# A change to a kernel

A Trainium2 kernel in raw Bass. Each change is traced through the code before it is run; then its result is given, and at the end why.

## The inputs

From the reference program:

~~~python
kernel_name = 'mk_xattn_ffn_d2_seqx_r4_2155e6'
~~~

The reference program's inputs, by name, type and shape:

~~~text
x: float32 [8, 256, 256]
ctx_1024: float32 [8, 256, 256]
mask_Bx1x1xS2_ff0: float32 [8, 1, 1, 256]
L0_xattn_cq_w: float32 [256, 256]
L0_xattn_cq_b: float32 [256]
L0_xattn_ck_w: float32 [256, 256]
L0_xattn_ck_b: float32 [256]
L0_xattn_cv_w: float32 [256, 256]
L0_xattn_cv_b: float32 [256]
L0_xattn_co_w: float32 [256, 256]
L0_xattn_co_b: float32 [256]
L0_xattn_co_g: float32 [256]
L0_xattn_co_be: float32 [256]
L0_xattn_sq_w: float32 [256, 256]
L0_xattn_sq_b: float32 [256]
L0_xattn_sk_w: float32 [256, 256]
L0_xattn_sk_b: float32 [256]
L0_xattn_sv_w: float32 [256, 256]
L0_xattn_sv_b: float32 [256]
L0_xattn_so_w: float32 [256, 256]
L0_xattn_so_b: float32 [256]
L0_xattn_so_g: float32 [256]
L0_xattn_so_be: float32 [256]
L0_xattn_fi_w: float32 [256, 1024]
L0_xattn_fi_b: float32 [1024]
L0_xattn_fo_w: float32 [1024, 256]
L0_xattn_fo_b: float32 [256]
L0_xattn_fo_g: float32 [256]
L0_xattn_fo_be: float32 [256]
L0_ffn_router_w: float32 [8, 256]
L0_ffn_router_b: float32 [8]
L0_ffn_experts_inter: float32 [7, 256, 1024]
L0_ffn_experts_out: float32 [7, 1024, 256]
L1_xattn_W_q: float32 [256, 256]
L1_xattn_b_q: float32 [256]
L1_xattn_W_k: float32 [256, 256]
L1_xattn_b_k: float32 [256]
L1_xattn_W_v: float32 [256, 256]
L1_xattn_b_v: float32 [256]
L1_xattn_W_o: float32 [256, 256]
L1_xattn_b_o: float32 [256]
L1_ffn_w_router: float32 [256]
L1_ffn_W1: float32 [256, 1024]
L1_ffn_b1: float32 [1024]
L1_ffn_W2: float32 [1024, 256]
L1_ffn_b2: float32 [256]
~~~

## The kernel

This version passes the check below. Parts that the changes do not touch are left out, as marked.

~~~python
from contextlib import ExitStack
import concourse.bass as bass
import numpy as np
from concourse import mybir
F32 = mybir.dt.float32
F32R = mybir.dt.float32r
U32 = mybir.dt.uint32
ACT = mybir.ActivationFunctionType
ALU = mybir.AluOpType
AX = mybir.AxisListType
P = 128
B, S, D, H = 8, 256, 256, 16
DH = D // H
NT = B * S // P
TB = S // P
KD = D // P
HG = H // 2
F = 1024
KF = F // P
NE = 7
CAP = B * S // 8
K_SELECT = S // 2
EPS = 1e-5
QSCALE = float(1.0 / np.sqrt(DH))
MASK_ROW = 3 * DH
MAX_ROW = MASK_ROW + 2
SROWS = MASK_ROW + 2
NA = 2 * B
NSET = 3
STEP, F_STEP, E_STEP, M_STEP = 8, 6, 7, 5
T_F0 = STEP * (NA + 1) + 6.5
T_E0 = T_F0 + F_STEP * (B - 1) + 23.5
T_C0 = T_E0 + E_STEP * NE + 21
T_M0 = T_C0 + STEP * (B - 1) + 18.5
(R_CV, R_CO, R_CG, R_CBE, R_SV, R_SO, R_SG, R_SBE, R_FO, R_FG, R_FBE) = range(11)
(R_LV, R_LO, R_B2, R_RT) = range(4)
SEMS = '''x_ld0 x_ld1 w_ld0 w_ld1 w_ld2 w_ld3 wraw_ld0 wraw_ld1 w_lo_s rowsF_ld rowsC_ld small_ld rowsA_ld mw_ld mask_in mask_out zero_out
    ctx_ld ctx_hi_s x_ld2 mask_ld0 mask_ld1 mask_ld2 stk_k0 stk_k1 stk_k2 stk_q0 stk_q1 stk_q2 stk_m0 stk_m1 stk_m2
    ident_s zeros_s init_d init_p vext_s cols_s mask_s w0_hi w0_lo rw_done consts_s
    xn_var xn_ready h_ready ctx_ready hT_ps hT_hi_s hT_ready q_ps q_hi_s q_split k_ps k_hi_s k_split v_ps v_ready
    s_ps s_max mT_ps m_row st_ps exp_done pv_ps o_ev oT_ps o_norm aT_ps aT_hi_s aT_ready op_ps res_s ln_var resb_ready
    fT_ps fT_hi_s fT_ready fc1_ps gelu hid_hi hid_ready fc2_ps fres_s f_var f_sc f_nrm f_norm x_add f_var2 f_sc2 fh_ready
    lT_ps lT_hi_s lT_ready log_ps lg_done rt_e rt_exp rt_m cum_ps rt_idx scat
    ew_ld0 ew_ld1 ew_ld2 ew_ld3 xe_ld0 xe_ld1 xT_ps xT_s efc1_ps erelu efc2_ps y_ready st_y0 st_y1 kst_one
    gat_ld0 gat_ld1 gat_ld2 gat_ld3 comb_a comb_s xh_s score_s spread_s srow_ps onehot sel_ps selT_s ohT_ps ohT_s sig_t
    mfc1_ps mgelu mfc2_ps proc_s upd_ps x_out st_out dchain pchain'''.split()
class Chain:
    def __init__(self, eng, sem):
        self.eng, self.sem, self.n = eng, sem, 0
    def __call__(self, ins):
        self.n += 1
        ins.then_inc(self.sem, 1)
        self.eng.wait_ge(self.sem, self.n)
def side_by_side(*programs):
    waiting = [(next(p), n, p) for n, p in enumerate(programs)]
    while waiting:
        step, n, p = min(waiting, key=lambda w: w[:2])
        waiting.remove((step, n, p))
        try:
            waiting.append((next(p), n, p))
        except StopIteration:
            pass
def build(nc, x, ctxT, mask, wA, colA, rowA, fi, fo, fib, rw, rb, ein, eout, wC, colC, rowC, w1, w2, b1, out):
    moe_in = nc.dram_tensor("moe_in", [NE * CAP, D], F32, kind="Internal").ap()
    moe_out = nc.dram_tensor("moe_out", [NE * CAP + 1, D], F32, kind="Internal").ap()
    mask_dram = nc.dram_tensor("mask_dram", [B + 1, 2, HG, S], F32, kind="Internal").ap()
# ... lines 67 to 73 left out
    with scope[0] as root:
# ... lines 75 to 83 left out
        probs = [sb(f"prob{r}", [P, 2, TB, S]) for r in range(4)]
        hT_hi, hT_lo = sb("hT_hi", [P, KD, S], F32R), sb("hT_lo", [P, KD, S], F32R)
        c_hi = [sb(f"c_hi{i}", [P, KD, S], F32R) for i in range(2)]
        c_lo = [sb(f"c_lo{i}", [P, KD, S], F32R) for i in range(2)]
        aT_hi, aT_lo = sb("aT_hi", [P, KD, S], F32R), sb("aT_lo", [P, KD, S], F32R)
        oext = sb("oext", [P, 4, S])
        attn = sb("attn", [P, TB, D])
        res = sb("res", [P, TB, D])
        nmax = [sb(f"nmax{i}", [P, TB, 2, HG]) for i in range(2)]
        m_hi = sb("m_hi", [H, S], F32R)
# ... lines 94 to 102 left out
        cols = sb("cols", [P, 6, KD])
# ... lines 104 to 106 left out
        zeros = sb("zeros", [P, D])
        ctx_raw = sb("ctx_raw", [P, KD, S])
        wraw = [sb(f"wraw{i}", [P, 512]) for i in range(2)]
        rw_raw = sb("rw_raw", [P, KD, 8])
        tri, ones = zeros[:, 0:P], zeros[:, P:2 * P]
# ... lines 112 to 129 left out
        KS = [P, HG, S]
        *stacks, q_parts, k_parts, w1_hi, w1_lo, fi_hi, fi_lo = overlay(
            [(f"{which}st{j}", KS, F32R) for j in range(NSET) for which in "kq"]
            + [("q_parts", [P, 2, 2, S], F32R), ("k_parts", [P, 2, 2, S], F32R),
# ... lines 134 to 141 left out
        _, oh, ohT, proc, selT, cmp, spread, mg = overlay(
            [("fill_m", [P, 14336])]
            + [("oh", [P, TB, P]), ("ohT", [P, TB, P]), ("proc", [P, D]), ("selT", [P, KD, P]), ("cmp", [P, 2, S]), ("spread", [P, TB, P]),
# ... lines 145 to 150 left out
        sm = {k: sem(k) for k in SEMS}
# ... lines 152 to 155 left out
        def pe_project_T(pe, dst, w, src):
            for m in range(KD):
                for k in range(KD):
                    last = mm3(pe, dst[:, m * S:(m + 1) * S],
# ... lines 160 to 167 left out
        def pe_transpose(pe, dst, src):
            for k in range(KD):
                for t in range(TB):
                    last = pe.transpose(dst[:, k * S + t * P:k * S + (t + 1) * P], src[:, t, k * P:(k + 1) * P], ident[:])
# ... lines 172 to 180 left out
        ITEMS = range(3 * B)
# ... lines 182 to 199 left out
        def kv_start(n):
            return T_E0 + (n - NA + 5) * E_STEP if n in (NA, NA + 1) else start_of(n)
# ... lines 202 to 237 left out
        def e_hidden(e):
            return [probs[2 * (e % 2) + i][:].rearrange("p i t s -> p (i t s)") for i in range(2)]
        def e_out(e):
            return PV_PS if e % 2 == 0 else G[2]
        def mod_start(i):
            return T_M0 + M_STEP * i
        RT = dict(wts=0, rank=128, rmask=256, tmp=384, valid=512, slotx=640, gt=768, eq=1280, pick=1792, part=1920)
        with nc.Block() as block:
            @block.sync
            def _(sp):
                def setup():
                    yield -100
                    sp.dma_start(xres[:, 0:TB, :], x_t[:, 0:TB, :]).then_inc(sm["x_ld0"], 16)
                    yield -98
# ... lines 252 to 263 stand in the diff
                    sp.dma_start(xres[:, 4 * TB:NT, :], x_t[:, 4 * TB:NT, :]).then_inc(sm["x_ld2"], 16)
                    sp.dma_start(fibc[:], fib).then_inc(sm["small_ld"], 16)
                    sp.dma_start(rbr[:], rb.to_broadcast([P, 8])).then_inc(sm["small_ld"], 16)
                    sp.dma_start(rw_raw[:], rw.rearrange("(k p) n -> p k n", p=P)).then_inc(sm["small_ld"], 16)
                    sp.dma_start(b1c[:], b1).then_inc(sm["small_ld"], 16)
                    yield 44
                    sp.wait_ge(sm["zeros_s"], 1)
                    for i in range(NE * CAP // P):
                        sp.dma_start(moe_in[i * P:(i + 1) * P, :], zeros[:]).then_inc(sm["zero_out"], 16)
                    sp.dma_start(moe_out[NE * CAP:NE * CAP + 1, :], zeros[0:1, :]).then_inc(sm["zero_out"], 16)
                    yield STEP * B + 32
                    sp.wait_ge(sm["h_ready"], B)
                    sp.dma_start(rows[:, R_CO:R_CBE + 1, :], rowA[R_FO:R_FBE + 1].unsqueeze(0).to_broadcast([P, 3, D])).then_inc(sm["rowsF_ld"], 16)
                    yield T_F0 + 8
                    sp.wait_ge(sm["h_ready"], NA)
                    sp.dma_start(rows[:, R_SV:R_SBE + 1, :], rowC.unsqueeze(0).to_broadcast([P, 4, D])).then_inc(sm["rowsC_ld"], 16)
                    yield T_E0 + 2
                    sp.wait_ge(sm["fc1_ps"], KF // 2 * B)
                    sp.dma_start(m1w[:], w1.rearrange("(k p) n -> p k n", p=P)).then_inc(sm["mw_ld"], 16)
                    sp.dma_start(m2w[:], w2.rearrange("(k p) n -> p k n", p=P)).then_inc(sm["mw_ld"], 16)
                def weights():
                    for i in range(NCHUNK):
                        yield T_CHUNK[i] - (8 if i < 12 else 3)
                        if i >= 2:
                            sp.wait_ge(sm["w_lo_s"], i - 1)
# ... lines 289 to 291 left out
                def context(n):
                    yield kv_start(n) - 20 if n else -99
# ... lines 294 to 296 left out
                    sp.dma_start(ctx_raw[:], ctxT[n % B].rearrange("(k p) s -> p k s", p=P)).then_inc(sm["ctx_ld"], 16)
                def stack(n, which):
                    j = n % NSET
                    dst = qst[j] if which == "q" else kst[j]
                    for s in range(2):
                        for c in range(3):
                            sp.dma_start(dst[64 * s + DH * c:64 * s + DH * (c + 1), :, :].bitcast(F32), PARTS[which][c][:, s, :].bitcast(F32)).then_inc(sm[f"stk_{which}{j}"], 16)
                def stack_k(n):
                    j = n % NSET
                    yield kv_start(n) - 5 if n else -9
                    if n >= NA + NSET or NSET <= n < NA:
                        sp.wait_ge(sm["st_ps"], HG * (n - NSET + 1))
                    elif n >= NA:
                        sp.wait_ge(sm["kst_one"], n - NA + 1)
                    elif n:
                        sp.wait_ge(sm["init_p"], 2 * n)
# ... lines 313 to 319 stand in the diff
                    sp.wait_ge(sm["k_split"], n + 1)
                    stack(n, "k")
                def stack_q(n):
                    j, t0 = n % NSET, start_of(n)
                    yield t0 - 6.5
                    sp.wait_ge(sm["q_split"], n + 1)
                    if n >= NA + NSET or NSET <= n < NA:
                        sp.wait_ge(sm["st_ps"], HG * (n - NSET + 1))
                    elif n >= NA:
                        sp.wait_ge(sm["kst_one"], n - NA + 1)
                    elif n:
                        sp.wait_ge(sm["init_p"], 2 * n)
                    else:
                        sp.wait_ge(sm["init_d"], 2)
                    stack(n, "q")
                    yield t0 + 9.3
                    sp.wait_ge(sm["m_row"], n + 1)
                    for s in range(2):
                        r = 64 * s + max_row(n)
                        sp.dma_start(qst[j][r:r + 1, :, :].bitcast(F32), m_hi[HG * s:HG * (s + 1), :].bitcast(F32)).then_inc(sm[f"stk_m{j}"], 16)
                def expert_weights(e):
                    yield (T_F0 + 2, T_F0 + 10, ffn_start(6) + 6, ffn_start(7) + 6, *(expert_start(k) + 7.5 for k in (0, 1, 4)))[e]
                    if e == 0:
                        sp.wait_ge(sm["st_ps"], HG * NA)
# ... lines 344 to 368 left out
                side_by_side(setup(), weights(), *(context(n) for n in ITEMS if layer(n) != SELF),
                             *(stack_k(n) for n in ITEMS), *(stack_q(n) for n in ITEMS),
# ... lines 371 to 373 left out
                sp.wait_ge(sm["zero_out"], 16 * (NE * CAP // P + 1))
            @block.tensor
            def _(pe):
                def source(n):
                    return (hT_hi, hT_lo) if layer(n) == SELF else (c_hi[n % 2], c_lo[n % 2])
                def queries(n):
                    t0 = start_of(n)
                    yield t0 - 12
                    if n == 0:
                        pe.wait_ge(sm["ident_s"], 2)
                    if n == NA:
                        pe.wait_ge(sm["k_split"], n + 2)
                    elif n in (1, NA + 1):
                        pe.wait_ge(sm["q_split"], n)
                    elif n:
                        pe.wait_ge(sm["k_split"], n)
                    if layer(n) == SELF:
                        pe.wait_ge(sm["h_ready"], n - B + 1)
                    else:
                        pe.wait_ge(sm["xn_ready"], n + 1 if n < B else n - B + 1)
                    pe_transpose(pe, G[0], hb(n)).then_inc(sm["hT_ps"], 1)
                    yield t0 - 10
                    pe.wait_ge(sm["hT_ready"], n + 1)
                    if n == 0:
                        pe.wait_ge(sm["w0_lo"], 2)
                    elif n == B:
                        pe.wait_ge(sm["w_lo_s"], 4)
                    pe_project_T(pe, G[0], W[layer(n)][0], (hT_hi, hT_lo)).then_inc(sm["q_ps"], 1)
                def keys_values(n):
                    t0, r = kv_start(n), n - first_of(n)
# ... lines 404 to 406 left out
                    elif n == NA + 1:
                        pe.wait_ge(sm["k_split"], n)
# ... lines 409 to 414 left out
                    elif n == NA:
                        pe.wait_ge(sm["w_lo_s"], NCHUNK)
# ... lines 417 to 428 left out
                def attention(n):
                    j, t0, last_item = n % NSET, start_of(n), end_of(n)
                    for p in range(HG):
# ... lines 432 to 439 left out
                        elif n != first_of(n) or p == HG:
                            pe.wait_ge(sm["s_max"], HG * n + p)
                        elif p >= 2:
                            pe.wait_ge(sm["s_max"], HG * n + p - 1)
                        for t in range(TB):
                            for s in range(2):
                                a, b = 64 * s, 64 * s + srows(n)
                                last = pe.matmul(score_pair(n, p)[:, 512 * s + S * t:512 * s + S * (t + 1)], qst[j][a:b, p, t * P:(t + 1) * P],
# ... lines 448 to 450 left out
                    pe.wait_ge(sm["s_max"], HG * (n + 1))
                    pe.wait_ge(sm["q_split"], min(n + 3, last_item))
                    if n >= last_item - 2:
                        if n == NA - 1:
                            pe.wait_ge(sm["fT_ready"], 1)
                        else:
                            pe.wait_ge(sm["k_split"], last_item)
# ... lines 458 to 460 left out
                    for p in range(HG):
# ... lines 462 to 464 left out
                        if n or p:
                            pe.wait_ge(sm["exp_done"], HG * n + p)
                        for t in range(TB):
                            for s in range(2):
                                a, b = 64 * s, 64 * s + max_row(n) + 1
                                last = pe.matmul(T_PS[:, 512 * s + S * t:512 * s + S * (t + 1)], kst[j][a:b, p, t * P:(t + 1) * P],
# ... lines 471 to 492 left out
                def pv(n, u):
                    yield start_of(n) + (13.6, 15.3, 18.2, 19.2)[u]
                    pe.wait_ge(sm["exp_done"], HG * n + 2 * u + 2)
# ... lines 496 to 501 left out
                    half_bank = PV_PS[:, S * (u % 2):S * (u % 2 + 1)]
                    for t in range(TB):
                        for i in range(4):
                            p, s = 2 * u + i // 2, i % 2
                            last = pe.matmul(half_bank[32 * i:32 * i + 32, :], vext[n % NSET][:, t, s * HG + p, :],
# ... lines 507 to 509 left out
                def ffn(f):
# ... lines 511 to 519 left out
                    for i, pair in enumerate((S_PS, T_PS)):
# ... lines 521 to 525 left out
                        elif i == 0:
                            pe.wait_ge(sm["w_lo_s"], 8)
                            pe.wait_ge(sm["s_max"], HG * NA)
                        else:
                            pe.wait_ge(sm["exp_done"], HG * NA)
                        for m in range(4 * i, 4 * i + 4):
                            for k in range(KD):
                                last = mm3(pe, pair[:, (m % 4) * S:(m % 4 + 1) * S], [v[:, k, m * P:(m + 1) * P] for v in (fi_hi, fi_lo)],
# ... lines 534 to 536 left out
                    for t in range(TB):
                        for k in range(KF):
                            yield t0 + 3.1 + 1.5 * t
                            if t == 0 and k % 4 == 0:
                                pe.wait_ge(sm["hid_ready"], 2 * f + k // 4 + 1)
                                if k == 0 and f == 0:
                                    pe.wait_ge(sm["w_lo_s"], 12)
# ... lines 544 to 569 left out
                def route(g):
# ... lines 571 to 580 left out
                    pe.matmul(G[2][:, 0:n].rearrange("p (t e) -> p t e", e=8), ones, msum[:].unsqueeze(1).to_broadcast([P, b - a, 8]),
                              start=False, stop=True).then_inc(sm["cum_ps"], 1)
                def expert(e):
# ... lines 584 to 594 left out
                    for i, pair in enumerate((S_PS, T_PS)):
# ... lines 596 to 603 left out
                        for m in range(4 * i, 4 * i + 4):
                            for k in range(KD):
                                last = pe.matmul(pair[:, (m % 4) * S:(m % 4 + 1) * S], win[:, k, m * P:(m + 1) * P], xT[:, k, :],
                                                 start=(k == 0), stop=(k == KD - 1))
                        last.then_inc(sm["efc1_ps"], 1)
                    for t in range(TB):
                        for k in range(KF):
# ... lines 611 to 619 left out
                            last = pe.matmul(dst[:, t * D:(t + 1) * D], hidden[k // 4][:, (k % 4) * S + t * P:(k % 4) * S + (t + 1) * P],
                                             wout[:, k, :], start=(k == 0), stop=(k == KF - 1))
                    last.then_inc(sm["efc2_ps"], 1)
                def mod(i):
# ... lines 624 to 637 left out
                    else:
                        pe.wait_ge(sm["s_max"], HG * 3 * B)
# ... lines 640 to 650 left out
                    if i == 0:
                        pe.wait_ge(sm["mw_ld"], 32)
                        pe.wait_ge(sm["exp_done"], HG * 3 * B)
# ... lines 654 to 673 left out
                        last = pe.matmul(PV_PS[:, t * D:(t + 1) * D], ohT[:, t, :], proc[:], start=True, stop=True)
                    last.then_inc(sm["upd_ps"], 1)
                side_by_side(*(queries(n) for n in ITEMS), *(keys_values(n) for n in ITEMS), *(attention(n) for n in ITEMS),
                             *(ffn(f) for f in range(B)), *(route(g) for g in range(len(GROUPS))), *(expert(e) for e in range(NE)),
                             *(mod(i) for i in range(B)))
            @block.scalar
            def _(act):
                def setup():
                    yield -100
                    act.dma_start(mrow, mask).then_inc(sm["mask_in"], 16)
                    yield -96
                    act.wait_ge(sm["ctx_ld"], 16)
                    act.activation(c_hi[0][:], ctx_raw[:], ACT.Copy).then_inc(sm["ctx_hi_s"], 1)
                    for i, at in ((1, -95), (0, -94), (2, -60), (3, -30)):
                        yield at
# ... lines 689 to 698 stand in the diff
                    part, col, bank = (q_parts, 2 * layer(n), G[0]) if which == "q" else (k_parts, 2 * layer(n) + 1, k_bank(n))
                    yield at
                    if n == 0 and which == "k":
                        act.wait_ge(sm["cols_s"], 35)
                    if n == NA and which == "k":
                        act.wait_ge(sm["rt_idx"], len(GROUPS))
                    act.wait_ge(sm[f"{which}_ps"], n + 1)
                    if n:
                        act.wait_ge(sm[f"stk_{which}{(n - 1) % NSET}"], 96 * used(n - 1))
                    for m in range(KD):
                        last = act.activation(part[:, 0, m, :], bank[:, m * S:(m + 1) * S], ACT.Identity, bias=cols[:, col, m:m + 1])
                    last.then_inc(sm[f"{which}_hi_s"], 1)
                def queries(n):
                    t0 = start_of(n)
                    yield t0 - 11.6
                    act.wait_ge(sm["hT_ps"], n + 1)
                    act.activation(flat(hT_hi[:]), G[0], ACT.Copy).then_inc(sm["hT_hi_s"], 1)
                    yield from high(n, "q", t0 - 9.4)
                def attention(n):
                    t0 = start_of(n)
                    for p in range(HG):
                        yield t0 + 11.6 + p
                        act.wait_ge(sm["st_ps"], HG * n + p + 1)
                        if n == NA and p < 4:
                            act.wait_ge(sm["efc2_ps"], NE)
                        if HG * n + p >= 4:
                            act.wait_ge(sm["pv_ps"], (HG * n + p - 4) // 2 + 1)
# ... lines 726 to 732 left out
                def evacuate(n, u):
# ... lines 734 to 737 left out
                    act.activation(oext[:, u, :], PV_PS[:, S * (u % 2):S * (u % 2 + 1)], ACT.Copy).then_inc(sm["o_ev"], 1)
# ... lines 739 to 742 left out
                def ffn(f):
# ... lines 744 to 748 left out
                    for m in range(KF):
# ... lines 750 to 752 left out
                        if m == 0 and f == 0:
                            act.wait_ge(sm["small_ld"], 80)
# ... lines 755 to 758 left out
                        act.activation(g[m // 4][:, (m % 4) * S:(m % 4 + 1) * S], (S_PS, T_PS)[m // 4][:, (m % 4) * S:(m % 4 + 1) * S], ACT.Gelu,
# ... lines 760 to 813 left out
                side_by_side(setup(), mask_rows(), *(queries(n) for n in ITEMS), *(high(n, "k", kv_start(n) - 6.4 if n else -14.5) for n in ITEMS), *(attention(n) for n in ITEMS),
# ... lines 815 to 817 left out
            def _(gp):
                ch = Chain(gp, sm["pchain"])
                def setup():
                    yield -100
                    gp.memset(half[:], -0.5).then_inc(sm["ident_s"], 1)
                    ch(gp.memset(ident[:], 0.0))
                    gp.affine_select(out=ident[:], in_=ident[:], compare_op=ALU.not_equal, fill=1.0, base=0,
                                     pattern=[[-1, P]], channel_multiplier=1).then_inc(sm["ident_s"], 1)
                    gp.memset(zeros[:], 0.0).then_inc(sm["zeros_s"], 1)
                    gp.memset(qst[0][:].bitcast(F32), 1.0).then_inc(sm["init_d"], 1)
                    for j in range(NSET):
                        yield -14 + 8 * j
                        gp.memset(vext[j][:], 1.0).then_inc(sm["vext_s"], 1)
                        if j:
                            gp.memset(qst[j][:].bitcast(F32), 1.0).then_inc(sm["init_p"], 1)
                            gp.memset(kst[j][:].bitcast(F32), 1.0).then_inc(sm["init_p"], 1)
                    yield STEP * B + 20
                    gp.wait_ge(sm["zero_out"], 16 * (NE * CAP // P + 1))
                    gp.wait_ge(sm["mask_out"], 48)
                    ch(gp.memset(tri, 1.0))
                    gp.affine_select(out=tri, in_=tri, compare_op=ALU.is_ge, fill=0.0, base=0, pattern=[[1, P]],
                                     channel_multiplier=-1).then_inc(sm["consts_s"], 1)
                    gp.memset(ones, 1.0).then_inc(sm["consts_s"], 1)
                    ch(gp.memset(lower[:], 1.0))
                    gp.affine_select(out=lower[:], in_=lower[:], compare_op=ALU.is_gt, fill=0.0, base=0, pattern=[[1, 8], [-1, 8]],
                                     channel_multiplier=0).then_inc(sm["consts_s"], 1)
                    gp.memset(msum[:], 0.0).then_inc(sm["consts_s"], 1)
                    gp.iota(rno[:], pattern=[[1, 2], [0, 8]], base=0, channel_multiplier=0, allow_small_or_imprecise_dtypes=True).then_inc(sm["consts_s"], 1)
                    gp.iota(ebase[:], pattern=[[CAP, 8]], base=-1 - NE * CAP, channel_multiplier=0,
                            allow_small_or_imprecise_dtypes=True).then_inc(sm["consts_s"], 1)
                    yield T_C0 + 20
                    gp.wait_ge(sm["w_lo_s"], NCHUNK)
                    ch(gp.memset(infront, 1.0))
                    gp.affine_select(out=infront, in_=infront, compare_op=ALU.is_gt, fill=0.0, base=0, pattern=[[P, TB], [-1, S]],
                                     channel_multiplier=1).then_inc(sm["consts_s"], 1)
                    gp.iota(slot_no, pattern=[[1, P]], base=0, channel_multiplier=0, allow_small_or_imprecise_dtypes=True).then_inc(sm["consts_s"], 1)
                def weights():
                    for i in range(NCHUNK):
# ... lines 856 to 866 left out
                        gp.tensor_tensor(lo, raw, hi.bitcast(F32), ALU.subtract).then_inc(sm["w_lo_s"], 1)
                def router_weights():
                    yield 20
                    gp.wait_ge(sm["small_ld"], 80)
                    ch(gp.tensor_copy(rw_hi[:], rw_raw[:]))
                    gp.tensor_tensor(rw_lo[:], rw_raw[:], rw_hi[:].bitcast(F32), ALU.subtract).then_inc(sm["rw_done"], 1)
                def context(n):
                    yield kv_start(n) - 15
# ... lines 875 to 894 left out
                def affine(dst, src, g, be):
                    ch(gp.tensor_tensor(src, src, rows[:, g, :].unsqueeze(1).to_broadcast([P, TB, D]), ALU.mult))
                    return gp.tensor_tensor(dst, src, rows[:, be, :].unsqueeze(1).to_broadcast([P, TB, D]), ALU.add)
                def add_row(dst, row):
                    return gp.tensor_tensor(dst, dst, rows[:, row, :].unsqueeze(1).to_broadcast([P, TB, D]), ALU.add)
                def attention(n):
# ... lines 901 to 908 left out
                    if a == SECOND:
                        gp.wait_ge(sm["xn_ready"], n - B + 1)
                        if n == NA:
                            gp.wait_ge(sm["rowsC_ld"], 16)
                        add_row(xb(n), R_SV + R_LO).then_inc(sm["resb_ready"], 1)
                    else:
                        if n == 0:
                            gp.wait_ge(sm["rowsA_ld"], 16)
                        elif n == B:
                            gp.wait_ge(sm["small_ld"], 80)
# ... lines 919 to 921 left out
                    if n == 0:
                        gp.wait_ge(sm["small_ld"], 80)
# ... lines 924 to 932 left out
                def ffn(f):
                    t0 = ffn_start(f)
                    yield (STEP * (NA - 1) + 2.5) if f == 0 else t0 - 5
                    if f == 0:
                        gp.wait_ge(sm["rowsF_ld"], 16)
# ... lines 938 to 950 left out
                def scatter(g):
                    a, b = tiles_of(g)
                    for t in range(a, b):
                        yield group_start(g) + 4 + 0.6 * (t - a)
                        if t == a:
                            gp.wait_ge(sm["rt_idx"], g + 1)
                            gp.wait_ge(sm["fh_ready"], GROUPS[g][1])
                            gp.wait_ge(sm["zero_out"], 16 * (NE * CAP // P + 1))
# ... lines 959 to 972 left out
                def mod(i):
# ... lines 974 to 978 left out
                        gp.wait_ge(sm["comb_s"], B)
                    gp.tensor_copy(spread[:], score[:, i].unsqueeze(2).to_broadcast([P, TB, P])).then_inc(sm["spread_s"], 1)
                side_by_side(setup(), weights(), router_weights(), *(context(n) for n in ITEMS if n and layer(n) != SELF), *(attention(n) for n in ITEMS),
                             *(ffn(f) for f in range(B)), *(scatter(g) for g in range(len(GROUPS))), *(gather(b) for b in range(B)),
                             *(mod(i) for i in range(B)))
            @block.vector
            def _(dve):
                ch = Chain(dve, sm["dchain"])
                def setup():
                    yield -100
                    dve.memset(kst[0][:].bitcast(F32), 1.0).then_inc(sm["init_d"], 1)
                    yield -96
                    dve.wait_ge(sm["ctx_hi_s"], 1)
                    dve.tensor_tensor(c_lo[0][:], ctx_raw[:], c_hi[0][:].bitcast(F32), ALU.subtract).then_inc(sm["ctx_ready"], 1)
                    yield -93
# ... lines 994 to 1000 stand in the diff
                    dve.tensor_tensor(mhl[:, 1, :], mrow, mhl[:, 0, :].bitcast(F32), ALU.subtract).then_inc(sm["mask_s"], 1)
                def first_weights():
                    for count, (i, at) in enumerate(((1, -95), (0, -94), (2, -60), (3, -30))):
                        yield at
                        dve.wait_ge(sm["w0_hi"], count + 1)
                        dve.scalar_tensor_tensor(w0_lo[:, i], w0_raw[i], QSCALE if i == 0 else 1.0, w0_hi[:, i].bitcast(F32),
                                                 ALU.mult, ALU.subtract).then_inc(sm["w0_lo"], 1)
                def second_stacks():
                    for e, j in ((2, 1), (3, 2), (6, 0)):
                        yield expert_start(e) + 8
                        dve.wait_ge(sm["efc2_ps"], e + 1)
                        dve.memset(kst[j][:].bitcast(F32), 1.0).then_inc(sm["kst_one"], 1)
                    yield T_C0 + 9
                    dve.wait_ge(sm["st_y0"], 16 * 4)
                    dve.wait_ge(sm["st_y1"], 16 * 3)
                    ch(dve.memset(vext[0][:], 1.0))
# ... lines 1017 to 1026 left out
                def split(n, which, at):
                    part, col, bank = (q_parts, 2 * layer(n), G[0]) if which == "q" else (k_parts, 2 * layer(n) + 1, k_bank(n))
                    yield at
                    if n == 0 and which == "k":
                        dve.wait_ge(sm["cols_s"], 35)
                    dve.wait_ge(sm[f"{which}_hi_s"], n + 1)
                    for m in range(KD):
                        last = dve.scalar_tensor_tensor(part[:, 1, m, :], bank[:, m * S:(m + 1) * S], cols[:, col, m:m + 1],
                                                        part[:, 0, m, :].bitcast(F32), ALU.add, ALU.subtract)
                    last.then_inc(sm[f"{which}_split"], 1)
                def queries(n):
                    t0 = start_of(n)
                    if layer(n) != SELF:
                        yield (-97, -25)[n] if n < 2 else t0 - 18
                        if n < 2:
                            dve.wait_ge(sm[f"x_ld{n}"], 16)
                        elif n in (2, 4):
                            dve.wait_ge(sm["x_ld2"], 8 * n)
                        if n:
                            dve.wait_ge(sm["xn_ready"], n if n < B else n - B)
                        if layer(n) == SECOND:
                            dve.wait_ge(sm["comb_s"], n - NA + 1)
                        stats(xb(n), 0).then_inc(sm["xn_var"], 1)
                    yield t0 - 11.2
                    dve.wait_ge(sm["hT_hi_s"], n + 1)
                    low(hT_hi, hT_lo, G[0]).then_inc(sm["hT_ready"], 1)
                    yield from split(n, "q", t0 - 8.8)
                def values(n):
                    yield kv_start(n) - 4
                    j = n % NSET
                    dve.wait_ge(sm["v_ps"], n + 1)
                    if n == 0:
                        dve.wait_ge(sm["rowsA_ld"], 16)
                    if n == B:
                        dve.wait_ge(sm["small_ld"], 80)
                    if n == NA:
                        dve.wait_ge(sm["rowsC_ld"], 16)
                    if n >= NSET:
                        dve.wait_ge(sm["pv_ps"], 4 * (n - NSET + 1))
                    else:
                        dve.wait_ge(sm["vext_s"], n + 1)
                    for t in range(TB):
                        last = dve.tensor_tensor(vext[j][:, t, :, 0:DH], G[1][:, t * D:(t + 1) * D].rearrange("p (h d) -> p h d", d=DH),
                                                 rows[:, R_SV if layer(n) else R_CV, :].rearrange("p (h d) -> p h d", d=DH), ALU.add)
                    last.then_inc(sm["v_ready"], 1)
                def attention(n):
                    j, t0 = n % NSET, start_of(n)
                    for p in range(HG):
                        yield t0 + 0.5 + p
                        dve.wait_ge(sm["s_ps"], HG * n + p + 1)
# ... lines 1077 to 1082 left out
                    dve.tensor_copy(m_hi[:], G[0][0:H, 0:S]).then_inc(sm["m_row"], 1)
                    yield t0 + 22
                    for t in range(TB):
# ... lines 1086 to 1088 left out
                        last = dve.tensor_tensor(attn[:, t, :].rearrange("p (s g d) -> p g s d", s=2, g=HG), grp[:, :, :, 0:DH],
                                                 rsum[:, t, :].rearrange("p (g s) -> p g s", s=2).unsqueeze(3).to_broadcast([P, HG, 2, DH]), ALU.mult)
# ... lines 1091 to 1113 left out
                def ffn(f):
# ... lines 1115 to 1146 left out
                    dve.tensor_tensor(lg[:, TB * f:TB * (f + 1), :], G[2][:, 0:16].rearrange("p (t e) -> p t e", e=8),
                                      rbr[:].unsqueeze(1).to_broadcast([P, TB, 8]), ALU.add).then_inc(sm["lg_done"], 1)
                def route(g):
# ... lines 1150 to 1168 left out
                    dve.tensor_tensor(tmp, lg[:, a:b, :], red[:, a:b].unsqueeze(2).to_broadcast(sh), ALU.subtract).then_inc(sm["rt_e"], 1)
# ... lines 1170 to 1173 left out
                    ch(dve.tensor_tensor(wts, wts, red[:, a:b].unsqueeze(2).to_broadcast(sh), ALU.mult))
                    theirs, mine = wts.unsqueeze(2).to_broadcast(sh2), wts.unsqueeze(3).to_broadcast(sh2)
                    dve.tensor_tensor(gt, theirs, mine, ALU.is_gt)
                    ch(dve.tensor_tensor(eq, theirs, mine, ALU.is_equal))
                    ch(dve.tensor_tensor(eq, eq, lower[:].unsqueeze(1).to_broadcast(sh2), ALU.mult))
# ... lines 1179 to 1183 left out
                    dve.tensor_tensor(pick, rank.unsqueeze(2).to_broadcast(sh3), rno[:].unsqueeze(1).to_broadcast(sh3), ALU.is_equal)
# ... lines 1185 to 1189 left out
                    ch(dve.tensor_tensor(slotx, cum, ebase[:].unsqueeze(1).to_broadcast(sh), ALU.add))
                    ch(dve.tensor_tensor(pick, pick, valid.unsqueeze(2).to_broadcast(sh3), ALU.mult))
                    ch(dve.tensor_tensor(part, pick, wts.unsqueeze(2).to_broadcast(sh3), ALU.mult))
                    ch(dve.tensor_reduce(wsel[:, a:b, :], part, AX.X, ALU.add))
                    ch(dve.tensor_tensor(part, pick, slotx.unsqueeze(2).to_broadcast(sh3), ALU.mult))
# ... lines 1195 to 1223 left out
                def mod(i):
# ... lines 1225 to 1229 left out
                    srow = G[0][:, 0:S]
                    for t in range(TB):
                        dve.tensor_scalar(cmp[:, 0, :], srow, score[:, i, t:t + 1], None, ALU.is_gt, ALU.add, accum_out=above[:, t, 0:1])
                        ch(dve.scalar_tensor_tensor(cmp[:, 1, :], srow, score[:, i, t:t + 1], infront[:, t, :], ALU.is_equal, ALU.mult, accum_out=above[:, t, 1:2]))
                    ch(dve.tensor_tensor(trank[:], above[:, :, 0], above[:, :, 1], ALU.add))
                    if i:
                        dve.wait_ge(sm["ohT_ps"], i)
                    for t in range(TB):
                        last = dve.tensor_scalar(oh[:, t, :], slot_no, trank[:, t:t + 1], None, ALU.is_equal)
                    last.then_inc(sm["onehot"], 1)
                    dve.wait_ge(sm["sig_t"], i + 1)
                    ch(dve.tensor_scalar(sig[:, i], sig[:, i], 0.5, 0.5, ALU.mult, ALU.add))
                    yield t0 + 4.5
                    dve.wait_ge(sm["mfc2_ps"], i + 1)
                    dve.tensor_tensor(proc[:], PV_PS[:, 0:D], rows[:, R_SV + R_B2, :], ALU.add).then_inc(sm["proc_s"], 1)
                    yield t0 + 6
                    dve.wait_ge(sm["upd_ps"], i + 1)
                    dve.wait_ge(sm["xh_s"], i + 1)
# ... lines 1248 to 1254 stand in the diff
    import numpy as _np
    import concourse.bacc as _bacc
    from concourse import mybir as _mybir
    from concourse.bass_utils import run_bass_kernel_spmd as _run
    g = {k: _np.asarray(v) for k, v in inputs.items()}
    def head_cols(w):
        return w.reshape(-1, 2, HG, DH).transpose(0, 1, 3, 2).reshape(w.shape)
    def head_col_bias(v):
        return v.reshape(2, HG, DH).transpose(2, 1, 0).reshape(P, 2)
    def col(v):
        return v.reshape(-1, P).T
    a, c = "L0_xattn_", "L1_xattn_"
    data = {
        "x": g["x"].reshape(B * S, D),
        "ctxT": g["ctx_1024"].transpose(0, 2, 1),
        "mask": g["mask_Bx1x1xS2_ff0"].reshape(B, S),
        "wA": _np.stack([head_cols(g[a + "cq_w"]), head_cols(g[a + "ck_w"]), g[a + "cv_w"], g[a + "co_w"],
                         head_cols(g[a + "sq_w"]), head_cols(g[a + "sk_w"]), g[a + "sv_w"], g[a + "so_w"]]),
        "colA": _np.stack([head_col_bias(g[a + n]) for n in ("cq_b", "ck_b", "sq_b", "sk_b")], axis=1),
        "rowA": _np.stack([g[a + n] for n in ("cv_b", "co_b", "co_g", "co_be", "sv_b", "so_b", "so_g", "so_be", "fo_b", "fo_g", "fo_be")]),
# ... lines 1275 to 1277 left out
        "wC": _np.stack([head_cols(g[c + "W_q"].T), head_cols(g[c + "W_k"].T), g[c + "W_v"].T, g[c + "W_o"].T]),
        "colC": _np.stack([head_col_bias(g[c + n]) for n in ("b_q", "b_k")], axis=1),
        "rowC": _np.stack([g[c + "b_v"], g[c + "b_o"], g["L1_ffn_b2"], g["L1_ffn_w_router"]]),
# ... lines 1281 to 1288 left out
    args.append(nc.dram_tensor("out_0", (B * S, D), F32, kind="ExternalOutput").ap())
    build(nc, *args)
    r = _run(nc, [arrays], core_ids=[0])
    return r.results[0]["out_0"].reshape(B, S, D)
~~~

## The check

Each version is built for the chip and then run in the instruction-level simulator with its race detector on. The run must end, and the outputs must be finite and agree with the reference within bounds. A version can fail by a data race, a semaphore race, a deadlock, NaN or inf, wrong values, a read of memory that it has not written, or a refusal by the build. The simulator fills memory that was never written with NaN and refuses most reads of bytes that still belong to an earlier tile. The race detector takes semaphore waits and drains, with what follows from them, as order. Queue order serves between TensorE's matmuls and transposes, except in the row-tile case below; on another engine it does not order a compute instruction's write after an earlier compute instruction's read, whatever the distance. It also counts as data races, when nothing orders them, two engines on one PSUM bank and 32-partition quadrant, reads included; two matmuls from different row tiles of one tiling mode into one bank and quadrant; and two Pool instructions in which different Q7 cores both read or both write the same 16 partitions, the cores being counted from each operand's start partition. A wait on an engine's compute instruction covers its earlier compute instructions. Most reads of SBUF or PSUM bytes last written under another tensor's name are refused, padding included.

## Change 1, to the kernel above

~~~diff
--- before.py
+++ after.py
@@ -252,12 +252,12 @@
                     for i in (1, 0):
                         sp.dma_start(w0_raw[i], wA[i].rearrange("(k p) n -> p k n", p=P)).then_inc(sm[f"w_ld{i}"], 16)
                     sp.dma_start(cols[:, 0:4, :], colA).then_inc(sm["cols_s"], 16)
+                    sp.dma_start(cols[:, 4:6, :], colC).then_inc(sm["cols_s"], 16)
                     sp.dma_start(xres[:, TB:2 * TB, :], x_t[:, TB:2 * TB, :]).then_inc(sm["x_ld1"], 16)
                     sp.dma_start(w0_raw[2], wA[2].rearrange("(k p) n -> p k n", p=P)).then_inc(sm["w_ld2"], 16)
                     sp.dma_start(rows[:, 0:2, :], rowA[0:2].unsqueeze(0).to_broadcast([P, 2, D])).then_inc(sm["rowsA_ld"], 16)
                     sp.dma_start(w0_raw[3], wA[3].rearrange("(k p) n -> p k n", p=P)).then_inc(sm["w_ld3"], 16)
-                    sp.dma_start(cols[:, 4:6, :], colC).then_inc(sm["cols_s"], 16)
-                    yield -12
+                    yield -6.4
                     sp.dma_start(xres[:, 2 * TB:4 * TB, :], x_t[:, 2 * TB:4 * TB, :]).then_inc(sm["x_ld2"], 16)
                     yield 2
                     sp.dma_start(rows[:, 2:8, :], rowA[2:8].unsqueeze(0).to_broadcast([P, 6, D])).then_inc(sm["small_ld"], 16)
@@ -313,7 +313,7 @@
                     else:
                         sp.wait_ge(sm["init_d"], 2)
                     if n < B + NSET:
-                        sp.wait_ge(sm["mask_out"], 48)
+                        sp.wait_ge(sm["mask_out"], 32 if n < B else 48)
                         src = mask_dram[n] if n < B else mask_dram[B]
                         for s in range(2):
                             sp.dma_start(kst[j][64 * s + MASK_ROW:64 * s + MASK_ROW + 2, :, :].bitcast(F32), src).then_inc(sm[f"mask_ld{j}"], 16)
@@ -689,10 +689,11 @@
                         act.wait_ge(sm[f"w_ld{i}"], 16)
                         act.activation(w0_hi[:, i], w0_raw[i], ACT.Copy, scale=QSCALE if i == 0 else 1.0).then_inc(sm["w0_hi"], 1)
                 def mask_rows():
-                    yield -59
+                    yield -93
                     act.wait_ge(sm["mask_s"], 1)
                     for c in range(2):
                         act.dma_start(mask_dram[0:B, c], mhl[:, c, :].bitcast(F32).unsqueeze(1).to_broadcast([B, HG, S])).then_inc(sm["mask_out"], 16)
+                    yield -20
                     act.wait_ge(sm["zeros_s"], 1)
                     act.dma_start(mask_dram[B], zeros[0:2, :].unsqueeze(1).to_broadcast([2, HG, S])).then_inc(sm["mask_out"], 16)
                 def high(n, which, at):
@@ -994,7 +995,8 @@
                     dve.wait_ge(sm["cols_s"], 32)
                     for i in (0, 2, 4):
                         dve.tensor_scalar(cols[:, i, :], cols[:, i, :], QSCALE, None, ALU.mult).then_inc(sm["cols_s"], 1)
-                    yield -92
+                def mask_rows():
+                    yield -94.5
                     dve.wait_ge(sm["mask_in"], 16)
                     ch(dve.tensor_scalar(mrow, mrow, -3.0e38, None, ALU.max))
                     ch(dve.tensor_copy(mhl[:, 0, :], mrow))
@@ -1248,7 +1250,7 @@
                     for t in range(TB):
                         last = dve.scalar_tensor_tensor(xb(i)[:, t, :], PV_PS[:, t * D:(t + 1) * D], sig[:, i, t:t + 1], xb(i)[:, t, :], ALU.mult, ALU.add)
                     last.then_inc(sm["x_out"], 1)
-                side_by_side(setup(), first_weights(), second_stacks(), *(queries(n) for n in ITEMS), *(split(n, "k", kv_start(n) - 5.8 if n else -14.3) for n in ITEMS), *(values(n) for n in ITEMS),
+                side_by_side(setup(), mask_rows(), first_weights(), second_stacks(), *(queries(n) for n in ITEMS), *(split(n, "k", kv_start(n) - 5.8 if n else -14.3) for n in ITEMS), *(values(n) for n in ITEMS),
                              *(attention(n) for n in ITEMS), *(ffn(f) for f in range(B)), *(route(g) for g in range(len(GROUPS))),
                              *(expert(e) for e in range(NE)), *(keep(b) for b in range(B)), *(combine(b) for b in range(B)), *(mod(i) for i in range(B)))
 def kernel(**inputs):
~~~

### Trace

1. The hunks, in order.
- SP setup: the `colC` load to `cols[:, 4:6]` (`cols_s` +16) moves up behind `colA`; the `xres[:, 2*TB:4*TB]` load (`x_ld2` +16) moves from -12 to -6.4.
- SP `stack_k`: the `mask_out` threshold becomes 32 for n < 8 and stays 48 for n = 8..10.
- ACT `mask_rows`: the two mask stores move from -59 to -93; the zero-row store to `mask_dram[B]` gets its own step, -20.
- DVE: the mask arithmetic leaves `setup` (-92) for a program `mask_rows` at -94.5, touching `mrow`, `mhl`, `mask_s`.
- DVE `side_by_side` lists that program.

2. `cols_s`: two DMAs give 32, then three `tensor_scalar` increments give 35. The DVE wait of 32 precedes its own three increments, so only the full two loads meet it. Waits of 35 on ACT and DVE take the whole total. Reordering the loads leaves this intact.

3. Does the new DVE position form a cycle? DVE order is -95 (`w0_hi` >= 1), -94.5 (`mask_in` >= 16), -94 (`w0_hi` >= 2). ACT order is -100 mask load, -96, -95, -94 producing `w0_hi` 1 and 2, then -93 waiting for `mask_s` 1. The mask load is issued first on ACT, and DVE needs only `w0_hi` 1 before it. No cycle arises. Each `ch(...)` waits for its own count as it is emitted, so sharing `ch` among programs keeps its numbering consistent.

4. `x_ld2` at -6.4: SP first passes `stack_q(0)` at -6.5, which waits for `q_split` 1. That split belongs to item 0 and uses `x_ld0`. Item 2 waits for `x_ld2` >= 16. Can the second `x_ld2` DMA, in `setup` from step 2 on, feed that wait? With starts 8 apart, as STEP suggests (`start_of` is left out), `stack_q(1)` at 1.5 waits for `q_split` 2, made on DVE at -0.8 behind the `x_ld2` wait at -2. So the second increment comes behind the first wait. This closes through a cross-engine chain.

5. `mask_out`: the producers are
`act.dma_start(mask_dram[0:B, c], ...).then_inc(sm["mask_out"], 16)` for c = 0 and 1, then `act.wait_ge(sm["zeros_s"], 1)` and `act.dma_start(mask_dram[B], ...).then_inc(sm["mask_out"], 16)`.
The total is 48. Formerly every printed wait asked for 48, which requires all three. Now SP asks for 32 with n = 0 at step -9, while the zero-row store stands at -20 on ACT.

6. Is the third DMA held until the first two have landed, or until SP has passed its wait? Between -93 and -20 the printed ACT work is `w0_hi` for i = 2 and 3 at -60 and -30, with waits on `w_ld2` and `w_ld3`. Those semaphores belong to SP loads, not the mask stores. `zeros_s` comes from an early Pool memset. None of these follows from `mask_out`, and SP's wait for n = 0 is at -9, with no printed signal back to ACT before -20. The step numbers are only a build-time order and create no wait.

7. Does the ACT queue order completions? The Trainium skill's DMA page says completion is not FIFO per issuing engine: each participating SDMA engine adds its own increments, and two DMAs in flight sharing a semaphore can fill each other's count. So 16 from c = 0, 8 from c = 1 and 8 from the zero row meet 32. The value then does not prove that c = 1 landed, and SP reads `src = mask_dram[n]`, both planes, into `kst`. The wait can be met by different increments.

8. Later trips: n = 1 and n = 7 also ask for 32; none adds order before the first. For n = 8, 9 and 10 the wait is 48, so `mask_dram[B]` is complete when read. Pool's rewrite of `zeros` as `tri` still waits for 48, so the zero row's source is protected.

9. Operands are unchanged in dtype, shape and engine, and no buffer is added. The allocation lines of `mrow` and `mhl` are left out, so aliasing there stays unjudged. The mixed `mask_out` count stands on printed lines and needs no unlucky timing for an order-based detector. The same gap leaves the `mask_dram` read unordered with the c = 1 store, a data race as a consequence; the ambiguous wait on 32 is its root and is met at the first `stack_k`. The forecast is a semaphore race on `mask_out`.

Verdict before the run: it fails with a semaphore race (chance of passing: 10 in 100).

### Result

The version failed with a semaphore race.

~~~text
SemaphoreRace: SP (I-66) waits for semaphore $115 mask_out >= 32, which can be met by Activation (I-7363) (incremented it to 16), Activation (I-7364) (incremented it to 32) and also by Activation (I-7364) (incremented it to 32), Activation (I-7370) (incremented it to 48): on hardware the wait may pass after either.
~~~

## Trying a fix

Steps 5 to 7 found it: Activation (I-7363) and (I-7364) are the plane stores, (I-7370) the zero-row store. SP (I-66) at 32 may count the last one. ACT must wait for `mask_out` 32 before issuing it; this keeps the early wait and needs no new semaphore.

~~~diff
--- before.py
+++ after.py
@@ -695,4 +695,5 @@
                         act.dma_start(mask_dram[0:B, c], mhl[:, c, :].bitcast(F32).unsqueeze(1).to_broadcast([B, HG, S])).then_inc(sm["mask_out"], 16)
                     yield -20
+                    act.wait_ge(sm["mask_out"], 32)
                     act.wait_ge(sm["zeros_s"], 1)
                     act.dma_start(mask_dram[B], zeros[0:2, :].unsqueeze(1).to_broadcast([2, HG, S])).then_inc(sm["mask_out"], 16)
~~~

The zero-row increment now comes after both increments that SP counts, so 32 means both planes landed and 48 means all three. The two stores were issued earlier on ACT and depend on neither SP nor the new wait, so no cycle arises. What remains is a fault hidden behind the first, in the moved `x_ld2` load or in left-out aliases of `mrow` and `mhl`; that risk looks small. Chance of passing: 88 in 100.

The patched version passed the check.

The pass confirms the cause and shows no second fault; the patched version was not run on a chip. The patch cures the fault; in return the zero-row store, and the ACT work queued behind the new wait, are held until both planes have landed. "ACT must wait" is too strong: holding the store until SP has passed its wait would also serve. "depend on neither SP" is false: `act.wait_ge(sm["ctx_ld"], 16)` precedes them and counts an SP load; no cycle follows.

## Why change 1 failed

The deciding rule is that increments outside a wait's count that could stand in for counted ones must be ordered after the wait or after the increments it counts. The message states the ambiguity, and the Trainium skill's DMA page supports the rule for the chip. Before the change both printed waits asked for the whole total, which no subset can meet. SP could copy a mask plane that has not landed, so a chip is exposed too; how often was not run.

The trace in hindsight. The forecast was right, and steps 5 to 7 decided it. Step 3 errs with "DVE needs only `w0_hi` 1 before it": DVE also passes `x_ld0` >= 16 at -97 and `ctx_hi_s` >= 1 at -96. Both come from earlier SP and ACT work, so its no-cycle finding stands. Step 4 rests on the left-out `start_of`, as it admits, and step 6 covers only printed ACT work. The message confirms the ambiguous wait but does not name the item; n = 0 is likely. The data race of step 9 was not reported in the failing run; the patched version lacks it, since 32 now requires both planes.

To carry over. When a wait on a semaphore shared by several DMAs is lowered below their full total, check that the remaining DMAs cannot be issued until the wait has passed or the DMAs it counts have landed; step numbers and issue order on one queue do not ensure this.
